# A change to a kernel

A Trainium2 kernel in raw Bass. Each change is traced through the code before it is run; then its result is given, and at the end why.

## The inputs

From the reference program:

~~~python
kernel_name = 'mk_decoder_preln_d1_seqx_r8_fc4bb7'
~~~

The reference program's inputs, by name, type and shape:

~~~text
x: float32 [32, 128, 128]
ctx_1024: float32 [32, 77, 128]
L0_attn_Wq: float32 [128, 128]
L0_attn_bq: float32 [128]
L0_attn_Wk: float32 [128, 128]
L0_attn_bk: float32 [128]
L0_attn_Wv: float32 [128, 128]
L0_attn_bv: float32 [128]
L0_attn_Wo: float32 [128, 128]
L0_attn_bo: float32 [128]
L0_attn_m: float32 [16]
L0_xattn_fm_w: float32 [8, 8]
L0_xattn_fm_b: float32 [8]
L0_xattn_fc_w: float32 [128, 256]
L0_xattn_fc_b: float32 [128]
L0_ffn_router_w: float32 [16, 128]
L0_ffn_gate_up_proj: float32 [16, 128, 256]
L0_ffn_down_proj: float32 [16, 128, 128]
L0_ffn_shared_gate_w: float32 [512, 128]
L0_ffn_shared_up_w: float32 [512, 128]
L0_ffn_shared_down_w: float32 [128, 512]
~~~

## The kernel

This version passes the check below. Parts that the changes do not touch are left out, as marked.

~~~python
import math
from contextlib import ExitStack
import concourse.bass as bass
from concourse import mybir
ALU = mybir.AluOpType
ACT = mybir.ActivationFunctionType
AX = mybir.AxisListType
F32 = mybir.dt.float32
BF16 = mybir.dt.bfloat16
I32 = mybir.dt.int32
U32 = mybir.dt.uint32
P = 128
HEADS, HD = 16, 8
EX = 2 * HD
HALF = HEADS // 2
LN_EPS, L2_EPS = 1e-5, 1e-12
PARTS = 3
Q_PART = (0, 0, 0, 1, 1, 2)
K_PART = (0, 1, 2, 0, 1, 0)
Q_PART = (0, 0, 0, 1, 1, 2)
K_PART = (0, 1, 2, 0, 1, 0)
ROWS = len(Q_PART) * EX
SHIFT_ROWS = ROWS + PARTS
def decoder_layer(nc, t, out):
    B, S, D = t["x"].shape
    KEYS = t["ctx_1024"].shape[1]
    EXPERTS, _, FF3 = t["expert_w"].shape
    FF = FF3 // 3
    SF = t["shared_gateT"].shape[1]
    CH = SF // P
    TOK = B * S
    JP = 4
    NG = B // JP
    GT = JP * S
    JK = JP * KEYS
    JA = 2
    NA = B // JA
    NBUF = 4
    AHEAD = 4
    RING = 8
    TILES = TOK // P + EXPERTS
    SLOTS = TILES * P
    ROW = D + 4
    assert S == D == P and FF == P and HEADS * HD == D and GT == 512
    SCORE_SCALE = float(D) ** -0.5
    UNITS = ((0, 6), (6, 11), (11, 16))
    FIRST_PACK = (("ident", P), ("wqkv", 3 * D), ("bqkv", 3 * D), ("bo", D))
    SECOND_PACK = (("headmask", P), ("wo", D), ("fcb", D), ("signs", 2 * P), ("map_w", 2 * P), ("map_b", 1), ("signcol", 1),
                   ("before", P), ("expert_no", EXPERTS), ("tile_no", TILES), ("token_no", B))
    with ExitStack() as ctx:
        def sb(name, shape, dt=F32):
            return ctx.enter_context(nc.sbuf_tensor(name, shape, dt))
        def arena(name, size):
            start = nc.sbuf_base
            ctx.enter_context(nc.sbuf_tensor(name, [P, size // 4], F32))
            def phase():
                at = [start]
                def place(n, shape, dt=F32):
                    tile = nc.alloc_sbuf_tensor_at(n, shape, dt, offset=at[0])
                    words = 1
                    for d in shape[1:]:
                        words *= d
                    at[0] += -(-words * mybir.dt.size(dt) // 32) * 32
                    assert at[0] <= start + size, (n, at[0] - start)
                    return tile
                return place
            return phase
        def sem(name):
            return ctx.enter_context(nc.semaphore(name))
        bank = [ctx.enter_context(nc.psum_tensor(f"bank{i}", [P, 512], F32)) for i in range(8)]
        qparts = nc.dram_tensor("qparts", (NG, PARTS, EX, HEADS, GT), BF16).ap()
        kparts = nc.dram_tensor("kparts", (NG, PARTS, EX, HEADS, JK), BF16).ap()
        sorted_in = nc.dram_tensor("sorted_in", (SLOTS, ROW), F32).ap()
        routed = nc.dram_tensor("routed", (TOK + SLOTS, D), F32).ap()
# ... lines 75 to 82 left out
        ident, wqkv, bqkv, bo = (packed[n] for n in ("ident", "wqkv", "bqkv", "bo"))
# ... lines 84 to 88 left out
        before = sb("before_b", [P, P], BF16)
# ... lines 90 to 93 left out
        fcw = sb("fcw", [P, 2, D])
# ... lines 95 to 132 left out
        def seqs(tile, g, n=JP):
            return tile[:, bass.ds(g * n, n)]
        def is_first(g):
            return isinstance(g, int) and g == 0
        def wait_on_copy(v, semaphore, value):
            v.wait_ge(semaphore, value)
            v.tensor_copy(carrier[:], eps[:])
        LATE = [(fcw, "fc_wT"), (rw, "router_wT"), (sg, "shared_gateT"), (su, "shared_upT"), (sd, "shared_downT")]
        def sp_phase0(sp):
            sp.dma_start(m_col[:], t["m_col"]).then_inc(s["scale_in"], 16)
            sp.dma_start(xs[:, 0:JP], x_seq(0)).then_inc(x_in[0], 16)
            sp.dma_start(first_pack[:], t["first_pack"]).then_inc(s["const_in"], 16)
            sp.dma_start(seqs(xs, 1), x_seq(1)).then_inc(x_in[1], 16)
            sp.dma_start(second_pack[:], t["second_pack"]).then_inc(s["const2_in"], 16)
        def dve_phase0(v):
            v.memset(eps[:], LN_EPS)
            v.memset(ones_b[:], 1.0)
            v.memset(vals[:, :, :, EX:EX + 1], 1.0).then_inc(s["set"], 1)
            v.wait_ge(s["esc"], 1)
            v.tensor_scalar(inv_scale[:, 1:2], inv_scale[:, 0:1], 1.0, None, ALU.add).then_inc(s["esc_dve"], 1)
            v.wait_ge(s["esc_dve"], 1)
            v.reciprocal(inv_scale[:, 2:3], inv_scale[:, 1:2]).then_inc(s["esc_dve"], 1)
        def dve_constants(v):
            v.wait_ge(s["const_in"], 16)
            v.tensor_copy(ident_b[:], ident[:])
            v.wait_ge(s["const2_in"], 16)
            v.tensor_copy(before[:], before_f[:])
            v.tensor_copy(map_b[:, 0:1], packed["map_b"])
            v.tensor_tensor(map_w[:], map_w[:], signs[:], ALU.mult).then_inc(s["map_ready"], 1)
            v.tensor_tensor(map_b[:, 1:2], packed["map_b"], signcol[:], ALU.mult).then_inc(s["map_ready"], 1)
            v.wait_ge(s["inv_ready"], 1)
        def act_phase0(a):
            a.wait_ge(s["scale_in"], 16)
            a.activation(inv_scale[:, 0:1], m_col[:], ACT.Exp, scale=-1.0).then_inc(s["esc"], 1)
            a.wait_ge(s["esc_dve"], 2)
            a.activation(inv_scale[:, 3:4], inv_scale[:, 2:3], ACT.Exp, scale=-math.log(float(S))).then_inc(s["inv_ready"], 1)
        def x_seq(g):
            return t["x"][bass.ds(g * JP, JP)].rearrange("b p f -> p b f")
# ... lines 171 to 189 left out
        def sp_phase1(sp):
            with sp.Fori(1, NG // 2) as g2:
                for par in range(2):
                    sp.wait_ge(x_in[par], g2 * 16)
                    sp.dma_start(seqs(xs, g2 * 2 + par), x_seq(g2 * 2 + par)).then_inc(x_in[par], 16)
        def loop1(eng, step, after_first=None):
            def group(g2, k):
                if isinstance(g2, int):
                    g = g2 * 2 + k
                    return (g, g % 2, g // 2) if 0 <= g < NG else None
                return (g2 * 2 + k, k % 2, g2 + k // 2)
            def at(g2, k):
                step(group(g2, k + 3), group(g2, k + 2), group(g2, k + 1), group(g2, k))
# ... lines 203 to 211 left out
        def x_of(g, j):
            return xs[:, bass.ds(g * JP + j, 1)].rearrange("p o f -> p (o f)")
        def dve_phase1(v):
            def statistics(g, k, stat, mean):
                for j in range(JP):
                    i = v.bn_stats(ln_stats[k][:, j], x_of(g, j))
                i.then_inc(s[stat], 1)
                wait_on_copy(v, s[stat], g + 1)
                for j in range(JP):
                    i = v.bn_aggr(ln_mv[k][:, j], ln_stats[k][:, j])
                i.then_inc(s[mean], 1)
            def scale_and_bias(g, k, std_s, rstd_s, bias_s):
                v.wait_ge(s[std_s], g + 1)
                v.reciprocal(ln_rstd[k][:], ln_std[k][:]).then_inc(s[rstd_s], 1)
                v.wait_ge(s[rstd_s], g + 1)
                v.scalar_tensor_tensor(out=ln_bias[k][:], in0=ln_mv[k][:, :, 0], scalar=-1.0, in1=ln_rstd[k][:],
                                       op0=ALU.mult, op1=ALU.mult).then_inc(s[bias_s], 1)
            def step(first, front, middle, back):
# ... lines 230 to 244 left out
                if back:
# ... lines 246 to 250 left out
                    wait_on_copy(v, s["x1"], g + 1)
                    statistics(g, 1, "stat2", "mean2")
                    scale_and_bias(g, 1, "std2", "rstd2", "bias2")
                if front:
# ... lines 255 to 266 left out
        def act_phase1(a):
            def deviation(g, k, mean, std_s):
                a.wait_ge(s[mean], g + 1)
                a.activation(ln_std[k][:], ln_mv[k][:, :, 1], ACT.Sqrt, bias=eps[:]).then_inc(s[std_s], 1)
            def normalise(g, k, bias_s, dst, done):
                a.wait_ge(s[bias_s], g + 1)
                for j in range(JP):
                    i = a.activation(dst[:, j], x_of(g, j), ACT.Identity, scale=ln_rstd[k][:, j:j + 1], bias=ln_bias[k][:, j:j + 1])
                i.then_inc(s[done], 1)
            def step(first, front, middle, back):
# ... lines 277 to 280 left out
                if front:
                    g, par, _ = front
                    a.wait_ge(s["xT1p"], g + 1)
                    a.copy(xnT[par][:], bank[0][:]).then_inc(s["xT1"], 1)
                if first:
                    deviation(first[0], 0, "mean1", "std1")
# ... lines 287 to 296 left out
                if middle:
                    g = middle[0]
                    a.wait_ge(s["qTp"], g + 1)
                    a.copy(qT[:], bank[5][:]).then_inc(s["qT1"], 1)
                if back:
                    g = back[0]
                    a.wait_ge(s["xT2p"], g + 1)
                    a.copy(xT[:, bass.ds(g * GT, GT)], bank[7][:]).then_inc(s["xT2"], 1)
                if middle:
                    g = middle[0]
                    a.wait_ge(s["mwp"], g + 1)
                    a.copy(mw[:], bank[6][:]).then_inc(s["mw1"], 1)
            a.wait_ge(s["set"], 1)
            loop1(a, step)
# ... lines 311 to 326 left out
        def pe_phase1(pe):
            def keep_streaming(n):
                for _ in range(n):
                    pe.matmul(bank[0][:, 0:3 * D], ident[:], wqkv[:], start=True, stop=True)
            def step(first, front, middle, back):
                if back:
# ... lines 333 to 335 left out
                    for j in range(JP):
                        i = pe.matmul(bank[7][:, j * P:(j + 1) * P], qT[:, j * P:(j + 1) * P], mw[:, j * P:(j + 1) * P],
                                      start=True, stop=True)
                    i.then_inc(s["yp"], 1)
                if front:
                    g, par, _ = front
                    pe.wait_ge(s["xn1"], g + 1)
                    for j in range(JP):
                        i = pe.transpose(bank[0][:, j * P:(j + 1) * P], xn[par][:, j], ident[:])
                    i.then_inc(s["xT1p"], 1)
                    pe.wait_ge(s["xT1"], g + 1)
                    if not is_first(g):
                        pe.wait_ge(s["qkv1"], g * JP)
                    for j in range(JP):
                        pe.matmul(bank[1 + j][:, 0:3 * D], xnT[par][:, j * P:(j + 1) * P], wqkv[:],
                                  start=True, stop=True).then_inc(s["qkvp"], 1)
                if middle:
                    g, par, _ = middle
                    keep_streaming(2)
                    for j in range(JP):
                        pe.wait_ge(s["qkn1"], g * JP + (j + 1))
                        i = pe.transpose(bank[5][:, j * P:(j + 1) * P], qkv[par][:, j, 0:D], ident[:])
                        if j == JP - 1:
                            i.then_inc(s["qTp"], 1)
                        i = pe.matmul(bank[6][:, j * P:(j + 1) * P], qkv[par][:, j, 2 * D:3 * D], qkv[par][:, j, D:2 * D],
                                      start=True, stop=True)
                    i.then_inc(s["kvp"], 1)
                if back:
# ... lines 364 to 366 left out
                    for j in range(JP):
                        i = pe.transpose(bank[7][:, j * P:(j + 1) * P], xn2[par][:, j], ident[:])
                    i.then_inc(s["xT2p"], 1)
                if middle:
                    g = middle[0]
                    pe.wait_ge(s["mt1"], g + 1)
                    for j in range(JP):
                        i = pe.matmul(bank[6][:, j * P:(j + 1) * P], mt[:, j * P:(j + 1) * P], wo[:], start=True, stop=True)
                    i.then_inc(s["mwp"], 1)
            pe.wait_ge(s["const_in"], 16)
# ... lines 377 to 385 left out
        def loop2(eng, body):
            for par in range(2):
                body(par, par, 0)
            with eng.Fori(1, NG // 2) as g2:
                for par in range(2):
                    body(g2 * 2 + par, par, g2)
        def sp_phase2(sp):
            def ctx_load(g, par):
                sp.dma_start(ctx_s[par][:], t["ctx_1024"][bass.ds(g * JP, JP)].rearrange("b p f -> p b f")).then_inc(c_in[par], 16)
            for par in range(2):
                ctx_load(par, par)
            def sent(par, n):
                for hf in range(2):
                    sp.wait_ge(q_sent[par][hf], n * 16)
                    sp.wait_ge(k_sent[par][hf], n * 16)
            def body(g):
                par = g % 2
                for hf in range(2):
                    sp.wait_ge(s["klo"], g * 2 + (hf + 1))
                    sp.dma_start(kparts[g, :, hf * HD:(hf + 1) * HD].rearrange("a e h t -> (e h) a t"),
                                 kpart[par][hf][:]).then_inc(k_sent[par][hf], 16)
                for hf in range(2):
                    sp.wait_ge(s["qlo"], g * 2 + (hf + 1))
                    sp.dma_start(qparts[g, :, hf * HD:(hf + 1) * HD].rearrange("a e h t -> (e h) a t"),
                                 qpart[par][hf][:]).then_inc(q_sent[par][hf], 16)
# ... lines 411 to 422 left out
        def all_sent(eng, n):
            for par in range(2):
                for hf in range(2):
                    eng.wait_ge(q_sent[par][hf], n * 16)
                    eng.wait_ge(k_sent[par][hf], n * 16)
        def pe_phase2(pe):
            def body(g, par, g2):
                first = is_first(g)
                pe.wait_ge(c_in[par], g2 * 16 + 16)
                for j in range(JP):
                    i = pe.transpose(bank[0][:, j * KEYS:(j + 1) * KEYS], ctx_s[par][:, j], ident[0:KEYS, 0:KEYS])
                i.then_inc(s["ctxTp"], 1)
                pe.wait_ge(s["ctxT"], g + 1)
                if not first:
                    pe.wait_ge(s["khi"], g * 2)
                for hf in range(2):
                    pe.matmul(bank[1 + hf][:, 0:JK], map_w[:, hf], ctxT[:], start=True, stop=True).then_inc(s["zkp"], 1)
                if not first:
                    pe.wait_ge(s["qhi"], g * 2)
                for hf in range(2):
                    pe.matmul(bank[3 + hf][:], map_w[:, hf], xT[:, bass.ds(g * GT, GT)],
                              start=True, stop=True).then_inc(s["zqp"], 1)
                pe.wait_ge(s["kf"], g * 2 + 2)
                if not first:
                    pe.wait_ge(s["v_ready"], g * 2)
                for hf in range(2):
                    for j in range(JP):
                        i = pe.transpose(bank[5 + j // 2][0:KEYS, (j % 2) * 2 * P + hf * P:(j % 2) * 2 * P + (hf + 1) * P],
                                         kf[par][hf][:, j * KEYS:(j + 1) * KEYS], ident[:])
                i.then_inc(s["vp"], 1)
            pe.wait_ge(s["xT2"], NG)
            loop2(pe, body)
        def act_phase2(a):
            def features(g, par, g2, hf, z, f, part, zp, f_done, hi_done, lo, sent):
                a.wait_ge(s[zp], g * 2 + (hf + 1))
                if not (isinstance(g, int) and g < 2):
                    a.wait_ge(s[lo], g * 2 + (hf - 3))
                i = a.activation(f, z, ACT.Exp, bias=map_b[:, hf:hf + 1])
                if f_done is not None:
                    i.then_inc(s[f_done], 1)
                if not (isinstance(g, int) and g < 2):
                    a.wait_ge(sent, g2 * 16)
                a.activation(part[:, 0], z, ACT.Exp, bias=map_b[:, hf:hf + 1]).then_inc(s[hi_done], 1)
            def body(g, par, g2):
                a.wait_ge(s["ctxTp"], g + 1)
                a.copy(ctxT[:], bank[0][:, 0:JK]).then_inc(s["ctxT"], 1)
                for hf in range(2):
                    features(g, par, g2, hf, bank[1 + hf][:, 0:JK], kf[par][hf], kpart[par][hf],
# ... lines 471 to 475 left out
                for jj in range(2):
                    a.copy(vals[:, bass.ds(g * JP + 2 * jj, 2), :, 0:EX],
                           bank[5 + jj][0:KEYS].rearrange("p (j e h) -> p j h e", j=2, e=EX)).then_inc(s["v_ready"], 1)
            a.wait_ge(s["map_ready"], 2)
            loop2(a, body)
        def dve_phase2(v):
            def body(g, par, g2):
                if not is_first(g):
                    v.wait_ge(s["qlo"], g * 2)
                for hf in range(2):
                    v.wait_ge(s["qhi"], g * 2 + (hf + 1))
                    v.tensor_tensor(res_q[hf][:], qf[par][hf], qpart[par][hf][:, 0], ALU.subtract).then_inc(s["qres"], 1)
                for hf in range(2):
                    v.wait_ge(s["qres"], g * 2 + (hf + 1))
                    v.tensor_copy(qpart[par][hf][:, 1], res_q[hf][:]).then_inc(s["qmid"], 1)
                for hf in range(2):
                    v.wait_ge(s["qmid"], g * 2 + (hf + 1))
                    v.tensor_tensor(qpart[par][hf][:, 2], res_q[hf][:], qpart[par][hf][:, 1], ALU.subtract).then_inc(s["qlo"], 1)
            loop2(v, body)
        def pool_phase2(p):
            def body(g, par, g2):
                if not is_first(g):
                    p.wait_ge(s["klo"], g * 2)
                for hf in range(2):
                    p.wait_ge(s["khi"], g * 2 + (hf + 1))
                    p.tensor_tensor(res_k[hf][:], kf[par][hf], kpart[par][hf][:, 0], ALU.subtract).then_inc(s["kres"], 1)
                for hf in range(2):
                    p.wait_ge(s["kres"], g * 2 + (hf + 1))
                    p.tensor_tensor(kpart[par][hf][:, 1], res_k[hf][:], eps_p[:].broadcast_to([P, JK]), ALU.add).then_inc(s["kmid"], 1)
                for hf in range(2):
                    p.wait_ge(s["kmid"], g * 2 + (hf + 1))
                    p.tensor_tensor(kpart[par][hf][:, 2], res_k[hf][:], kpart[par][hf][:, 1], ALU.subtract).then_inc(s["klo"], 1)
# ... lines 508 to 515 left out
        PROBS = 6
        mx = sb3("mx", [P, JA, HEADS])
        mres = sb3("mres_s", [P, JA, HEADS])
        mpart = sb3("mpart", [P, JA, PARTS + 1, HEADS], BF16)
        mT = [sb3(f"mT{i}", [P, S], BF16) for i in range(2)]
        prob = [sb3(f"prob{i}", [KEYS, 4, S]) for i in range(PROBS)]
        avs = sb3("avs_s", [P, 512])
        rden = sb3("rden_s", [P, HEADS])
        avn = sb3("avn_s", [P, HEADS, EX])
        avnT = sb3("avnT", [P, 2 * P])
        LOADS = 16 * (len(Q_PART) + len(K_PART))
        HALF_LOADS = LOADS // 2
        def home(g, j):
            return g // 2 % NBUF, (g % 2) * JA + j
        def loads(g):
            return (g // 2 - 1) * HALF_LOADS
        def shifts(g):
            return (g // 2 + 1) * (16 * JA)
        def load(eng, group, i):
            r = group % NBUF
            landed = early_in[group] if group < 2 else parts_in[i % 2]
            eng.dma_start(qst[r][i:ROWS:len(Q_PART)], qparts[group, Q_PART[i]]).then_inc(landed, 16)
            eng.dma_start(kst[r][i:ROWS:len(K_PART)], kparts[group, K_PART[i]]).then_inc(landed, 16)
        def ones(sp, k):
            sp.dma_start(kst[k][ROWS:SHIFT_ROWS].rearrange("r h k -> r (h k)").bitcast(I32), t["ones"]).then_inc(s["ones_in"], 16)
        def sp_phase3(sp):
            for g in range(NA):
                if g == 1:
                    all_sent(sp, NG // 2)
                    sp.wait_ge(s["vp"], NG)
                    sp.wait_ge(s["ones_in"], 32)
                    for k in range(2, NBUF):
                        ones(sp, k)
                sp.wait_ge(s["mT"], g + 1)
                for j in range(JA):
                    at = j * (PARTS + 1) * HEADS
                    r, c = home(g, j)
                    sp.dma_start(qst[r][ROWS:SHIFT_ROWS, :, c * S:(c + 1) * S], mT[g % 2][at:at + PARTS * HEADS]).then_inc(m_in[g % 2], 16)
        AV_BANK = (4, 5)
        FC, MT = slice(2 * P, 3 * P), slice(3 * P, 3 * P + S // 2)
        STEPS = 4 * B
        def pe_phase3(pe):
            def scores(b, u):
                r, c = home(b // JA, b % JA)
                h0, h1 = UNITS[u]
                n = b * len(UNITS) + u
                if u == 0 and b % JP == 0 and b < 2 * JP:
                    pe.wait_ge(early_in[b // JP], LOADS)
                if u == 0 and b % JP == 0 and b >= 2 * JP:
                    for k in range(2):
                        pe.wait_ge(parts_in[k], loads(b // JA))
                if n >= 2:
                    pe.wait_ge(s["amax"], n - 1)
                for h in range(h0, h1):
                    i = pe.matmul(bank[n % 2][:, (h - h0) * KEYS:(h - h0 + 1) * KEYS],
                                  qst[r][0:ROWS, h, c * S:(c + 1) * S], kst[r][0:ROWS, h, c * KEYS:(c + 1) * KEYS],
                                  start=True, stop=True)
                i.then_inc(s["ap"], 1)
            def turn_shift(g):
                pe.wait_ge(s["mlo"], g + 1)
                if g > 0:
                    pe.wait_ge(s["mT"], g)
                b = g * JA + JA - AHEAD
                if b >= 3:
                    pe.wait_ge(s["x2"], b - 2)
                pe.transpose(bank[7][:, MT].bitcast(BF16), mpart[:].rearrange("p j a h -> p (j a h)"),
                             ident_b[:]).then_inc(s["mTp"], 1)
            def shifted(n):
                b, u = n // 4, n % 4
                g = b // JA
                r, t = home(g, b % JA)
                if u == 0 and b % JA == 0:
                    if g == 4:
                        pe.wait_ge(s["ones_in"], 64)
                    pe.wait_ge(m_in[g % 2], shifts(g))
                if n >= 2:
                    pe.wait_ge(s["expd"], n - 1)
                for c in range(4):
                    h = 4 * u + c
                    i = pe.matmul(bank[2 + n % 2][0:KEYS, c * S:(c + 1) * S],
                                  kst[r][0:SHIFT_ROWS, h, t * KEYS:(t + 1) * KEYS],
                                  qst[r][0:SHIFT_ROWS, h, t * S:(t + 1) * S], start=True, stop=True)
                i.then_inc(s["bp"], 1)
            def attend(n):
                b, u = n // 4, n % 4
                pe.wait_ge(s["expd"], n + 1)
                if u == 0 and b >= 2:
                    pe.wait_ge(s["avs"], b - 1)
                for c in range(4):
                    i = pe.matmul(bank[AV_BANK[b % 2]][32 * c:32 * c + EX + 1, u * P:(u + 1) * P],
                                  vals[:, b, 4 * u + c], prob[n % PROBS][:, c], start=True, stop=True)
                i.then_inc(s["avp"], 1)
            def turn_values(b):
                pe.wait_ge(s["avs"], b + 1)
                if b > 0:
                    pe.wait_ge(s["avn"], b)
                for u in range(4):
                    i = pe.transpose(bank[6][:, u * P:(u + 1) * P], avs[:, u * P:(u + 1) * P], ident[:])
                i.then_inc(s["tavp"], 1)
            def turn_back(b):
                pe.wait_ge(s["avn"], b + 1)
                if b > 0:
                    pe.wait_ge(s["x2"], b)
                pe.wait_ge(s["mT"], min((b + 2 + AHEAD) // JA, NA))
                for k in range(2):
                    i = pe.transpose(bank[7][:, k * P:(k + 1) * P], avn[:, k * HALF:(k + 1) * HALF].rearrange("p h e -> p (h e)"), ident[:])
                i.then_inc(s["t2p"], 1)
            def project(b):
                pe.wait_ge(s["t2"], b + 1)
                for k in range(2):
                    i = pe.matmul(bank[7][:, FC], avnT[:, k * P:(k + 1) * P], fcw[:, k], start=(k == 0), stop=(k == 1))
                i.then_inc(s["fcp"], 1)
            pe.wait_ge(s["ones_in"], 32)
            pe.wait_ge(s["weights_in"], 16 * len(LATE))
            pe.wait_ge(s["v_ready"], 2 * NG)
            for b in range(AHEAD):
                for u in range(len(UNITS)):
                    scores(b, u)
                if b >= JA and b % JA == 0:
                    turn_shift(b // JA - 1)
            for _ in range(5):
                pe.matmul(bank[AV_BANK[0]][:, 0:2 * P], ident[:], fcw[:].rearrange("p k f -> p (k f)"), start=True, stop=True)
            for n in range(STEPS):
                b, u = n // 4, n % 4
                shifted(n)
                if u == 1 and b >= 1:
                    for k in range(4):
                        attend(4 * (b - 1) + k)
                if u != 1 and b + AHEAD < B:
                    scores(b + AHEAD, (0, None, 1, 2)[u])
                if u == 0 and b % JA == 0 and (b + AHEAD) // JA - 1 < NA:
                    turn_shift((b + AHEAD) // JA - 1)
                if u == 2 and b >= 2:
                    turn_back(b - 2)
                if u == 3 and b >= 1:
                    turn_values(b - 1)
                if u == 3 and b >= 2:
                    project(b - 2)
            for k in range(4):
                attend(4 * (B - 1) + k)
            turn_back(B - 2)
            project(B - 2)
            turn_values(B - 1)
            turn_back(B - 1)
            project(B - 1)
        def dve_phase3(v):
            def maxima(b, u):
                h0, h1 = UNITS[u]
                n = b * len(UNITS) + u
                v.wait_ge(s["ap"], n + 1)
                v.tensor_reduce(mx[:, b % JA, h0:h1], bank[n % 2][:, 0:(h1 - h0) * KEYS].rearrange("p (h k) -> p h k", k=KEYS),
                                AX.X, ALU.max, negate=True).then_inc(s["amax"], 1)
            def parts(g):
                v.wait_ge(s["amax"], (g + 1) * (3 * JA))
                if g > 0:
                    v.wait_ge(s["mTp"], g)
                v.tensor_copy(mpart[:, :, 0], mx[:]).then_inc(s["mhi"], 1)
                v.wait_ge(s["mhi"], g + 1)
                v.tensor_tensor(mres[:], mx[:], mpart[:, :, 0], ALU.subtract).then_inc(s["mres"], 1)
                v.wait_ge(s["mres"], g + 1)
                v.tensor_copy(mpart[:, :, 1], mres[:]).then_inc(s["mmid"], 1)
                v.wait_ge(s["mmid"], g + 1)
                v.tensor_tensor(mpart[:, :, 2], mres[:], mpart[:, :, 1], ALU.subtract).then_inc(s["mlo"], 1)
            def divide(b):
                v.wait_ge(s["tavp"], b + 1)
                if b > 0:
                    v.wait_ge(s["x2"], b)
                av = bank[6][:].rearrange("p (h w) -> p h w", w=32)
                v.reciprocal(rden[:], av[:, :, EX:EX + 1].rearrange("p h o -> p (h o)")).then_inc(s["rden"], 1)
                v.wait_ge(s["rden"], b + 1)
                if b > 0:
                    v.wait_ge(s["t2p"], b)
                v.tensor_tensor(avn[:], av[:, :, 0:EX], rden[:].rearrange("p (h o) -> p h o", o=1).broadcast_to([P, HEADS, EX]),
                                ALU.mult).then_inc(s["avn"], 1)
            def add_attention(b):
                v.wait_ge(s["xb2"], b + 1)
                v.wait_ge(s["fcp"], b + 1)
                v.tensor_tensor(xs[:, b], bank[7][:, FC], xs[:, b], ALU.add).then_inc(s["x2"], 1)
            def statistics(b):
                v.bn_stats(stats3[:, b], xs[:, b]).then_inc(s["stat3"], 1)
            v.wait_ge(s["ones_rows"], 1)
            for b in range(AHEAD):
                for u in range(len(UNITS)):
                    maxima(b, u)
                if b % JA == JA - 1:
                    parts(b // JA)
            for b in range(B):
                for u in range(len(UNITS)):
                    if b + AHEAD < B:
                        maxima(b + AHEAD, u)
                if b % JA == JA - 1 and b + AHEAD < B:
                    parts((b + AHEAD) // JA)
                if b >= 2:
                    add_attention(b - 2)
                if b >= 1:
                    divide(b - 1)
                if b >= 2:
                    statistics(b - 2)
            add_attention(B - 2)
            divide(B - 1)
            statistics(B - 2)
            add_attention(B - 1)
            wait_on_copy(v, s["x2"], B)
            statistics(B - 1)
        def act_phase3(a):
            def copy_shift(g):
                a.wait_ge(s["mTp"], g + 1)
                if g >= 2:
                    a.wait_ge(m_in[g % 2], shifts(g - 2))
                a.copy(mT[g % 2][:], bank[7][:, MT].bitcast(BF16)).then_inc(s["mT"], 1)
            def exponentials(n):
                a.wait_ge(s["bp"], n + 1)
                if n >= PROBS:
                    a.wait_ge(s["avp"], n - PROBS + 1)
                a.activation(prob[n % PROBS][:].rearrange("p c t -> p (c t)"), bank[2 + n % 2][0:KEYS], ACT.Exp,
                             scale=SCORE_SCALE).then_inc(s["expd"], 1)
            def copy_values(b):
                a.wait_ge(s["avp"], 4 * b + 4)
                if b > 0:
                    a.wait_ge(s["tavp"], b)
                a.copy(avs[:], bank[AV_BANK[b % 2]][:]).then_inc(s["avs"], 1)
            def copy_back(b):
                a.wait_ge(s["t2p"], b + 1)
                if b > 0:
                    a.wait_ge(s["fcp"], b)
                a.copy(avnT[:], bank[7][:, 0:2 * P]).then_inc(s["t2"], 1)
            for g in range(AHEAD // JA - 1):
                copy_shift(g)
            for n in range(STEPS):
                b, u = n // 4, n % 4
                exponentials(n)
                if u == 0 and b % JA == 0 and (b + AHEAD) // JA - 1 < NA:
                    copy_shift((b + AHEAD) // JA - 1)
                if u == 1 and b >= 1:
                    copy_values(b - 1)
                if u == 2 and b >= 2:
                    copy_back(b - 2)
            copy_values(B - 1)
            copy_back(B - 2)
            copy_back(B - 1)
        def pool_phase3(p):
            def add_bias(b):
                p.tensor_tensor(xs[:, b], xs[:, b], fcb[:], ALU.add).then_inc(s["xb2"], 1)
            p.wait_ge(s["xn2"], NG)
            for b in range(JA):
                add_bias(b)
# ... lines 762 to 775 left out
        N_LG = B * EXPERTS
# ... lines 777 to 810 left out
        def bc(ap, n):
            return ap.rearrange("p (m o) -> p m o", o=1).broadcast_to([P, ap.shape[1], n])
        def rep(ap, n):
            return ap.rearrange("p (o m) -> p o m", o=1).broadcast_to([P, n, ap.shape[1]])
        def dve_phase4(v):
            def step(i):
                steps[0] += 1
                i.then_inc(s["r_step"], 1)
                v.wait_ge(s["r_step"], steps[0])
            steps = [0]
            def gated(g, c):
                v.wait_ge(s["silu"], g * CH + (c + 1))
                v.tensor_tensor(act[c][:], bank[BK_UP[c % 2]][:], s_g[c % 2][:], ALU.mult).then_inc(s["act"], 1)
            def add_down(g, par):
                v.wait_ge(s["downp"], g + 1)
                x_g = seqs(xs, g).rearrange("p j f -> p (j f)")
                v.tensor_tensor(x_g, bank[BK_DOWN[par]][:], x_g, ALU.add).then_inc(s["x3"], 1)
# ... lines 828 to 850 left out
            step(v.scalar_tensor_tensor(out=wrk3, in0=wrk3, scalar=-float(EXPERTS), in1=rep(expert_no[:], B),
                                        op0=ALU.mult, op1=ALU.add))
            step(v.tensor_reduce(low[:], wrk3, AX.X, ALU.min))
            step(v.tensor_tensor(oh3, wrk3, bc(low[:], EXPERTS), ALU.is_equal))
            v.tensor_copy(oh_b[:], oh[:]).then_inc(s["oh"], 1)
# ... lines 856 to 886 left out
            step(v.tensor_reduce(owner_f[:], owner_w[:], AX.X, ALU.add))
            step(v.tensor_scalar(owner_f[:], owner_f[:], float(EXPERTS - 1), None, ALU.min))
            v.tensor_copy(owner[:], owner_f[:]).then_inc(s["etile"], 1)
            for c in range(1, CH):
# ... lines 891 to 900 left out
            def mixed_gated(m):
                v.wait_ge(s["silu"], ALONE * CH + m + 1)
                v.tensor_tensor(act[m % CH][:], bank[MIX_UP][:], s_g[m % 2][:], ALU.mult).then_inc(s["act"], 1)
            def mixed_add(g):
                v.wait_ge(s["downp"], g + 1)
                x_g = seqs(xs, g).rearrange("p j f -> p (j f)")
                v.tensor_tensor(x_g, bank[MIX_DOWN][:], x_g, ALU.add).then_inc(s["x3"], 1)
            def mul(n, r):
                v.wait_ge(s["tsilu"], n + 1)
                v.tensor_tensor(t_act[r % 2][:], bank[2 + r % 2][:, P:2 * P], t_sg[r % 2][:], ALU.mult).then_inc(s["tact"], 1)
            def leave(n, r, k):
                v.wait_ge(s["tyd"], n + 1)
                if n >= RING:
                    v.wait_ge(t_out[r], k * 16)
                v.tensor_copy(t_no[r][:], t_row[r][:, D:D + 1].bitcast(I32))
                v.tensor_copy(t_y[r][:], bank[TILE_DOWN[r % 2]][:, 0:D]).then_inc(s["ty"], 1)
            def body(n, r, k):
                if not last_tile(n, 1):
                    mul(n + 1, (r + 1) % RING)
                leave(n, r, k)
                if mixed(n, 2) is not None:
                    mixed_gated(mixed(n, 2))
                if mixed(n, 5) is not None and mixed(n, 5) % CH == CH - 1:
                    mixed_add(ALONE + mixed(n, 5) // CH)
            mul(0, 0)
# ... lines 926 to 932 left out
        BK_GATE, BK_UP, BK_DOWN = (0, 1), (2, 7), (3, 4)
        BK_LOGITS, BK_LG = (2, 5), 6
        BK_RANK, BK_COUNT = 5, 6
        SCALED = -(-B // (2 * CH - 1))
        ALONE = NG - 2
        PACE = TILES // ((NG - ALONE) * CH)
        MIX_GATE, MIX_UP, MIX_DOWN = 6, 7, 5
        TILE_TURN, TILE_DOWN = 0, (1, 4)
        def loop_shared(eng, body):
            body(0, 0)
            body(1, 1)
            with eng.Fori(1, ALONE // 2) as g2:
                for k in range(2):
                    body(g2 * 2 + k, k)
        def last_tile(n, lead):
            return n >= TILES - lead
        def loop_tiles(body):
            for n in range(TILES):
                body(n, n % RING, n // RING)
        def mixed(n, at):
            return n // PACE if n % PACE == at else None
        def act_phase4(a):
            a.wait_ge(s["mean3"], 1)
            a.activation(std[:], mv[:, :, 1], ACT.Sqrt, bias=eps[:]).then_inc(s["std3"], 1)
            for i in range(NG + 1):
                if i < NG:
                    a.wait_ge(s["hTp"], i + 1)
                    a.copy(xT[:, i * GT:(i + 1) * GT], bank[i % 2][:]).then_inc(s["hT"], 1)
                if i >= 1:
                    a.wait_ge(s["lgp"], i)
                    if i >= 3:
                        a.wait_ge(s["lgtp"], i - 2)
                    a.copy(lgT[(i - 1) % 2][:], bank[BK_LOGITS[i % 2]][0:EXPERTS]).then_inc(s["lgT"], 1)
            a.wait_ge(s["lg"], 1)
            a.activation(score[:], esc[:], ACT.Exp, scale=-1.0).then_inc(s["escore"], 1)
            def shared(g, par):
                for c in range(CH):
                    a.wait_ge(s["gup"], g * CH + (c + 1))
                    if not (is_first(g) and c < 2):
                        a.wait_ge(s["act"], g * CH + (c - 1))
                    a.activation(s_g[c % 2][:], bank[BK_GATE[c % 2]][:], ACT.Silu).then_inc(s["silu"], 1)
                    if isinstance(g, int):
                        n = g * CH + c
                        if n == 1:
                            a.wait_ge(s["sc_ready"], 1)
                            a.wait_ge(s["h_kept"], NG)
                        for b in range(max(n - 1, 0) * SCALED, min(n * SCALED, B)):
                            a.activation(h_rows[:, b, 0:D], h_rows[:, b, 0:D], ACT.Copy, scale=posf[:, b:b + 1]).then_inc(s["rows"], 1)
            loop_shared(a, shared)
            def turned(n, r):
                a.wait_ge(s["tTp"], n + 1)
                a.copy(t_hT[r % 2][:], bank[TILE_TURN][:, 0:P]).then_inc(s["tT"], 1)
            def gated(n, r):
                a.wait_ge(s["tgup"], n + 1)
                a.activation(t_sg[r % 2][:], bank[2 + r % 2][:, 0:P], ACT.Silu).then_inc(s["tsilu"], 1)
            def mixed_silu(m):
                a.wait_ge(s["gup"], ALONE * CH + m + 1)
                a.wait_ge(s["act"], ALONE * CH + m - 1)
                a.activation(s_g[m % 2][:], bank[MIX_GATE][:], ACT.Silu).then_inc(s["silu"], 1)
            def body(n, r, k):
                if not last_tile(n, 2):
                    turned(n + 2, (r + 2) % RING)
                if not last_tile(n, 1):
                    gated(n + 1, (r + 1) % RING)
                if mixed(n, 2) is not None:
                    mixed_silu(mixed(n, 2))
                if n >= 2 and not last_tile(n, RING - 2):
                    load_rows(n + (RING - 2), (r + RING - 2) % RING)
            def load_rows(n, r):
                if n >= RING:
                    a.wait_ge(s["ty"], n - (RING - 1))
                a.dma_start(t_row[r][:], sorted_in[bass.ds(n * P, P)]).then_inc(t_in[r], 16)
# ... lines 1005 to 1011 left out
        def pool_phase4(p):
            p.wait_ge(s["x2"], B)
            p.memset(h_rows[:, :, D:ROW], 0.0).then_inc(s["rows"], 1)
            p.wait_ge(s["rows"], 1)
# ... lines 1016 to 1025 left out
            def body(n, r, k):
                p.wait_ge(s["ty"], n + 1)
                p.indirect_dma_start(out=routed, out_offset=bass.IndirectOffsetOnAxis(ap=t_no[r][:].bitcast(U32), axis=0),
                                     in_=t_y[r][:], in_offset=None).then_inc(t_out[r], 16)
            loop_tiles(body)
        def pe_phase4(pe):
            for i in range(NG + 2):
                if i < NG:
# ... lines 1034 to 1036 left out
                    for j in range(JP):
                        m = pe.transpose(bank[i % 2][:, j * P:(j + 1) * P], xn[i % 2][:, j], ident[:])
                    m.then_inc(s["hTp"], 1)
                if 1 <= i <= NG:
                    pe.wait_ge(s["hT"], i)
                    pe.matmul(bank[BK_LOGITS[i % 2]][0:EXPERTS], rw[:], xT[:, (i - 1) * GT:i * GT], start=True, stop=True).then_inc(s["lgp"], 1)
                if i >= 2:
                    pe.wait_ge(s["lgT"], i - 1)
                    for j in range(JP):
                        b = (i - 2) * JP + j
                        m = pe.transpose(bank[BK_LG][:, b * EXPERTS:(b + 1) * EXPERTS], lgT[i % 2][:, j * P:(j + 1) * P], ident[0:EXPERTS, 0:EXPERTS])
                    m.then_inc(s["lgtp"], 1)
            def down(g, par, c):
                pe.wait_ge(s["act"], g * CH + (c + 1))
                for j in range(JP):
                    i = pe.matmul(bank[BK_DOWN[par]][:, j * D:(j + 1) * D], act[c][:, j * P:(j + 1) * P], sd[:, c],
                                  start=(c == 0 and j == 0), stop=(c == CH - 1), skip_group_check=True)
                if c == CH - 1:
                    i.then_inc(s["downp"], 1)
            def shared(g, par):
                first = is_first(g)
                for c in range(CH):
# ... lines 1059 to 1061 left out
                    pe.matmul(bank[BK_UP[c % 2]][:], su[:, c * P:(c + 1) * P], xT[:, bass.ds(g * GT, GT)],
                              start=True, stop=True).then_inc(s["gup"], 1)
                    if c > 0:
                        down(g, par, c - 1)
                    elif not first:
                        down(g - 1, 1 - par, CH - 1)
                    if first and c == 1:
                        pe.wait_ge(s["oh"], 1)
                        pe.matmul(bank[BK_RANK][:], before[:], oh_b[:], start=True, stop=True)
                        pe.matmul(bank[BK_COUNT][:], ones_b[:], oh_b[:], start=True, stop=True).then_inc(s["rankp"], 1)
            loop_shared(pe, shared)
            down(ALONE - 1, 1, CH - 1)
            def mixed_gate(m):
                pe.wait_ge(s["act"], ALONE * CH + m)
                g = ALONE + m // CH
                pe.matmul(bank[MIX_GATE][:], sg[:, (m % CH) * P:(m % CH + 1) * P], xT[:, g * GT:(g + 1) * GT], start=True, stop=True)
            def mixed_up(m):
                g = ALONE + m // CH
                pe.matmul(bank[MIX_UP][:], su[:, (m % CH) * P:(m % CH + 1) * P], xT[:, g * GT:(g + 1) * GT],
                          start=True, stop=True).then_inc(s["gup"], 1)
            def mixed_down(m):
                g, c = ALONE + m // CH, m % CH
                pe.wait_ge(s["act"], ALONE * CH + m + 1)
                if c == 0:
                    pe.wait_ge(s["x3"], g)
                for j in range(JP):
                    i = pe.matmul(bank[MIX_DOWN][:, j * D:(j + 1) * D], act[c][:, j * P:(j + 1) * P], sd[:, c],
                                  start=(c == 0 and j == 0), stop=(c == CH - 1), skip_group_check=True)
                if c == CH - 1:
                    i.then_inc(s["downp"], 1)
            def turn(n, r, k):
                pe.wait_ge(t_in[r], k * 32 + 32)
                if n >= 1:
                    pe.wait_ge(s["tT"], n)
                i = pe.transpose(bank[TILE_TURN][:, 0:P], t_row[r][:, 0:D], ident[:])
                i.then_inc(s["tTp"], 1)
            def gate_up(n, r):
                pe.wait_ge(s["tT"], n + 1)
                if n >= 2:
                    pe.wait_ge(s["tact"], n - 1)
                if n == 1:
                    pe.wait_ge(s["x3"], ALONE - 1)
                pe.matmul(bank[2 + r % 2][:, 0:P], t_w[r][:, 0:FF], t_hT[r % 2][:], start=True, stop=True)
                pe.matmul(bank[2 + r % 2][:, P:2 * P], t_w[r][:, FF:2 * FF], t_hT[r % 2][:], start=True, stop=True).then_inc(s["tgup"], 1)
            def body(n, r, k):
                if not last_tile(n, 1):
# ... lines 1108 to 1113 left out
                if n == 1:
                    pe.wait_ge(s["x3"], ALONE)
                pe.matmul(bank[TILE_DOWN[r % 2]][:, 0:D], t_act[r % 2][:], t_w[r][:, 2 * FF:FF3], start=True, stop=True).then_inc(s["tyd"], 1)
                if mixed(n, 0) is not None:
                    mixed_gate(mixed(n, 0))
# ... lines 1119 to 1127 left out
            def load_ring(n0, again):
                expert = [sp.value_load(owner[0:1, bass.ds(n0 + r, 1)], min_val=0, max_val=EXPERTS - 1) for r in range(RING)]
                for r in range(RING):
                    if again:
                        sp.wait_ge(s["tyd"], n0 + (r + 1 - RING))
                    sp.dma_start(t_w[r][:], t["expert_w"][bass.ds(expert[r], 1)].rearrange("o h f -> (o h) f")).then_inc(t_in[r], 16)
# ... lines 1134 to 1145 left out
        def store(sp, g):
            sp.wait_ge(s["res_add"], g + 1)
            sp.dma_start(out[g * JP:(g + 1) * JP].rearrange("b p f -> p b f"), xs[:, g * JP:(g + 1) * JP]).then_inc(s["res_out"], 16)
        def sp_fill(sp):
            sp.dma_start(sorted_in.rearrange("(p j) r -> p j r", p=P), t["fill"]).then_inc(s["filled"], 16)
            for dst, name in LATE:
                sp.dma_start(dst[:], t[name]).then_inc(s["weights_in"], 16)
            for k in range(2):
                ones(sp, k)
        def pool_fill(p):
            p.memset(eps_p[:], 0.0)
            p.memset(mpart[:], 0.0).then_inc(s["ones_rows"], 1)
        block = ctx.enter_context(nc.Block())
        @block.sync
        def _(sp):
            sp_phase0(sp)
            sp_phase1(sp)
            sp_fill(sp)
            sp_phase2(sp)
            sp_phase3(sp)
            sp_phase4(sp)
        @block.gpsimd
        def _(p):
            pool_fill(p)
            pool_phase1(p)
            pool_phase2(p)
            pool_phase3(p)
            pool_phase4(p)
        @block.tensor
        def _(pe):
            pe_phase1(pe)
            pe_phase2(pe)
            pe_phase3(pe)
            pe_phase4(pe)
        @block.vector
        def _(v):
            dve_phase0(v)
            dve_phase1(v)
            dve_phase2(v)
            dve_phase3(v)
            dve_phase4(v)
        @block.scalar
        def _(a):
            act_phase0(a)
            act_phase1(a)
            act_phase2(a)
            act_phase3(a)
            act_phase4(a)
def kernel(**inputs):
# ... lines 1195 to 1198 left out
    B, S, D = x.shape
# ... lines 1200 to 1213 left out
    def over_rows(name):
        return np.broadcast_to(np.asarray(inputs[name]), (P, D))
    def number_rows(row):
        return np.tile(np.asarray(row, dtype=f32), (P, 1))
# ... lines 1218 to 1220 left out
    fm_w = np.tile(np.repeat(np.asarray(inputs["L0_xattn_fm_w"]).T, HEADS, axis=1), (HEADS, 2))
# ... lines 1222 to 1234 left out
    for name, a in arrays.items():
        a = np.ascontiguousarray(a)
        feed[f"in_{name}"] = a
        t[name] = nc.dram_tensor(f"in_{name}", a.shape, mybir.dt.from_np(a.dtype), kind="ExternalInput").ap()
    out = nc.dram_tensor("out_x", (B, S, D), F32, kind="ExternalOutput").ap()
# ... lines 1240 to 1243 left out
~~~

## The check

Each version is built for the chip and then run in the instruction-level simulator with its race detector on. The run must end, and the outputs must be finite and agree with the reference within bounds. A version can fail by a data race, a semaphore race, a deadlock, NaN or inf, wrong values, a read of memory that it has not written, or a refusal by the build. The simulator fills memory that was never written with NaN and refuses most reads of bytes that still belong to an earlier tile.

## Change 1, to the kernel above

~~~diff
--- before.py
+++ after.py
@@ -553,6 +553,7 @@
                     sp.dma_start(qst[r][ROWS:SHIFT_ROWS, :, c * S:(c + 1) * S], mT[g % 2][at:at + PARTS * HEADS]).then_inc(m_in[g % 2], 16)
         AV_BANK = (4, 5)
         FC, MT = slice(2 * P, 3 * P), slice(3 * P, 3 * P + S // 2)
+        MT_BANK = AV_BANK[0]
         STEPS = 4 * B
         def pe_phase3(pe):
             def scores(b, u):
@@ -575,10 +576,7 @@
                 pe.wait_ge(s["mlo"], g + 1)
                 if g > 0:
                     pe.wait_ge(s["mT"], g)
-                b = g * JA + JA - AHEAD
-                if b >= 3:
-                    pe.wait_ge(s["x2"], b - 2)
-                pe.transpose(bank[7][:, MT].bitcast(BF16), mpart[:].rearrange("p j a h -> p (j a h)"),
+                pe.transpose(bank[MT_BANK][:, MT].bitcast(BF16), mpart[:].rearrange("p j a h -> p (j a h)"),
                              ident_b[:]).then_inc(s["mTp"], 1)
             def shifted(n):
                 b, u = n // 4, n % 4
@@ -601,6 +599,8 @@
                 pe.wait_ge(s["expd"], n + 1)
                 if u == 0 and b >= 2:
                     pe.wait_ge(s["avs"], b - 1)
+                if u == 0 and b % JA == 0:
+                    pe.wait_ge(s["mT"], min((b + AHEAD) // JA, NA))
                 for c in range(4):
                     i = pe.matmul(bank[AV_BANK[b % 2]][32 * c:32 * c + EX + 1, u * P:(u + 1) * P],
                                   vals[:, b, 4 * u + c], prob[n % PROBS][:, c], start=True, stop=True)
@@ -616,7 +616,6 @@
                 pe.wait_ge(s["avn"], b + 1)
                 if b > 0:
                     pe.wait_ge(s["x2"], b)
-                pe.wait_ge(s["mT"], min((b + 2 + AHEAD) // JA, NA))
                 for k in range(2):
                     i = pe.transpose(bank[7][:, k * P:(k + 1) * P], avn[:, k * HALF:(k + 1) * HALF].rearrange("p h e -> p (h e)"), ident[:])
                 i.then_inc(s["t2p"], 1)
@@ -634,7 +633,7 @@
                 if b >= JA and b % JA == 0:
                     turn_shift(b // JA - 1)
             for _ in range(5):
-                pe.matmul(bank[AV_BANK[0]][:, 0:2 * P], ident[:], fcw[:].rearrange("p k f -> p (k f)"), start=True, stop=True)
+                pe.matmul(bank[AV_BANK[1]][:, 0:2 * P], ident[:], fcw[:].rearrange("p k f -> p (k f)"), start=True, stop=True)
             for n in range(STEPS):
                 b, u = n // 4, n % 4
                 shifted(n)
@@ -643,14 +642,16 @@
                         attend(4 * (b - 1) + k)
                 if u != 1 and b + AHEAD < B:
                     scores(b + AHEAD, (0, None, 1, 2)[u])
+                if u == 0 and b >= 2:
+                    turn_values(b - 2)
+                if u == 0 and b >= 3:
+                    project(b - 3)
                 if u == 0 and b % JA == 0 and (b + AHEAD) // JA - 1 < NA:
                     turn_shift((b + AHEAD) // JA - 1)
                 if u == 2 and b >= 2:
                     turn_back(b - 2)
-                if u == 3 and b >= 1:
-                    turn_values(b - 1)
-                if u == 3 and b >= 2:
-                    project(b - 2)
+            turn_values(B - 2)
+            project(B - 3)
             for k in range(4):
                 attend(4 * (B - 1) + k)
             turn_back(B - 2)
@@ -703,14 +704,16 @@
                 for u in range(len(UNITS)):
                     if b + AHEAD < B:
                         maxima(b + AHEAD, u)
+                    if u == 0 and b >= 2:
+                        divide(b - 2)
+                    if u == 0 and b >= 3:
+                        add_attention(b - 3)
+                        statistics(b - 3)
                 if b % JA == JA - 1 and b + AHEAD < B:
                     parts((b + AHEAD) // JA)
-                if b >= 2:
-                    add_attention(b - 2)
-                if b >= 1:
-                    divide(b - 1)
-                if b >= 2:
-                    statistics(b - 2)
+            divide(B - 2)
+            add_attention(B - 3)
+            statistics(B - 3)
             add_attention(B - 2)
             divide(B - 1)
             statistics(B - 2)
@@ -722,7 +725,7 @@
                 a.wait_ge(s["mTp"], g + 1)
                 if g >= 2:
                     a.wait_ge(m_in[g % 2], shifts(g - 2))
-                a.copy(mT[g % 2][:], bank[7][:, MT].bitcast(BF16)).then_inc(s["mT"], 1)
+                a.copy(mT[g % 2][:], bank[MT_BANK][:, MT].bitcast(BF16)).then_inc(s["mT"], 1)
             def exponentials(n):
                 a.wait_ge(s["bp"], n + 1)
                 if n >= PROBS:
~~~

### Trace

1. The diff in order.
 - `MT_BANK = AV_BANK[0]` names bank 4.
 - `turn_shift`: output moves from bank 7 to bank 4, columns `MT` = 384 to 447; the `x2` wait goes.
 - `attend`: a new `mT` wait at u == 0 for even b.
 - `turn_back`: its `mT` wait goes.
 - The five warm-up matmuls move from bank 4 to bank 5.
 - PE loop: `turn_values(b - 2)` and `project(b - 3)` move to u == 0; a tail `turn_values(B - 2)`, `project(B - 3)` is added.
 - DVE loop: `divide(b - 2)`, then `add_attention(b - 3)`, `statistics(b - 3)`, after the u == 0 maxima; a tail is added. Semaphores `tavp`, `x2`, `avn`, `fcp`.
 - `copy_shift`: reads bank 4.

2. New operand. `mpart` has JA * 4 * 16 = 128 columns, so the bf16 transpose yields 128 two-byte elements, which is 64 fp32 words: columns 384 to 447 bitcast to BF16. The run has unit step, even length and a 4-byte start. The Trainium skill's PSUM page says each element then lands at its own address. ACT reads the same range in the same bank. The operand is sound.

3. Can `turn_shift` overwrite live values in bank 4? `attend` of even b writes columns u * 128 onward, so its u = 3 part covers 384 to 511. At b = 2, `turn_shift(2)` follows `turn_values(0)`, which waits `avs` >= 1, so `copy_values(0)` has finished reading bank 4. At b = 4, `turn_values(2)` waits `avs` >= 3 before `turn_shift(3)`. At b = 0, nothing has been attended. The line `pe.wait_ge(s["avs"], b + 1)` closes it.

4. Can the next `attend` destroy the shift before ACT copies it? `attend(0)` waits `mT` >= min(4 // 2, NA) = 2, which counts `copy_shift(0)` and `copy_shift(1)`. `attend` for b = 2 waits 3, matching g = 2 issued at b = 2. For the last even b, the minimum with NA caps the count at the number of shifts that exist. Odd b uses bank 5 and needs no such wait. The new `attend` wait closes it. Both copies lie early enough in ACT's order: `copy_shift(1)` at n = 0, and `copy_shift(2)` at n = 8, while `attend` of b = 2 comes at n = 13.

5. Does the start of phase 3 meet a phase 2 reader of bank 4 or 5? PE waits `v_ready` >= 2 * NG first. Those increments sit on ACT's last copies from banks 5 and 6, and the feature code is partly left out, though its printed call precedes them in `body`; ACT is a strict FIFO queue by the skill's tensor engine page. `turn_shift(0)` additionally waits `mlo` >= 1. The warm-up matmuls touch bank 5, whose first later writer is `attend` for b = 1 on the same engine. Nothing is found here.

6. Bank 7 after the move. The two removed waits, `x2` in `turn_shift` and `mT` in `turn_back`, guarded the shift's share of bank 7. Only `turn_back` (0 to 255), `project` (256 to 383), ACT's `copy_back` and DVE's `add_attention` remain there. `turn_back(b)` still waits `x2` >= b, and `project(b)` waits `t2` >= b + 1. Those keep PE, ACT and DVE apart.

7. PE and ACT at the moved places, first trips. At b = 2, u = 0, `turn_values(0)` needs `avs` >= 1; ACT issues `copy_values(0)` at b = 1, u = 1, after `attend(0..3)`, so it is reachable. DVE's `divide(0)` then meets `tavp` >= 1, skips its b > 0 waits, and raises `avn` to 1. `turn_back(0)` at b = 2, u = 2 passes, and `copy_back(0)` raises `t2` to 1. At b = 3, u = 0, `turn_values(1)` needs `avs` >= 2 and `avn` >= 1: both are met, so `tavp` becomes 2. `project(0)` needs `t2` >= 1: met, `fcp` = 1.

8. DVE at b = 3. The order is `maxima(7, 0)`, `divide(1)`, `add_attention(0)`, `statistics(0)`. Is every wait of `divide(1)` met by something before it? Its lines are:
 - `v.wait_ge(s["tavp"], b + 1)`: needs 2, met by step 7.
 - `if b > 0: v.wait_ge(s["x2"], b)`: needs `x2` >= 1.
 The printed increment of `x2` is in `add_attention`: `v.tensor_tensor(xs[:, b], bank[7][:, FC], xs[:, b], ALU.add).then_inc(s["x2"], 1)`. At this point, no `add_attention` has been issued: at b = 2 the guard `b >= 3` is false, and at b = 3 the call stands after `divide(1)`. So `x2` is 0 and its first increment lies behind the wait, on the same queue.

9. Was that count satisfiable before? In the old order, trip b ran `add_attention(b - 2)` and then `divide(b - 1)`, which waits `x2` >= b - 1. Additions 0 to b - 2 make exactly b - 1. The new order lags the addition by one more than the division: at trip b, `divide(b - 2)` wants b - 2 additions, while only 0 to b - 4 have run, which is b - 3. It is one short on every trip from b = 3. The diff leaves `divide` unchanged.

10. Can another engine raise `x2`? `turn_back` only waits on it, and pool_phase4 waits `x2` >= B, which equals one increment for each of the B additions. Part of pool_phase3 is left out, but a further increment there would break that count. With `S == 128`, NG a count of groups of four, and loops reaching `NG // 2` beyond 1, B exceeds 3, so the trip b = 3 exists.

11. How the stall spreads. DVE stops in `divide(1)`, so `avn` stays 1. PE reaches b = 3, u = 2, where `turn_back(1)` waits `avn` >= 2 and stops. `maxima(7, 1)` never runs, so `amax` stops too. ACT then waits for `bp` and `t2p`, and SP for `mT`. The tail repeats the same order, `divide(B - 2)` ahead of `add_attention(B - 3)`, but it is never reached.

12. Weighing. The bank 4 sharing is closed by `avs` and the new `mT` wait. The self-wait on `x2` in DVE's queue does not depend on timing: it occurs on every schedule, at trip 3 of phase 3, before any output of the layer exists. The forecast is a hang.

Verdict before the run: it deadlocks (chance of passing: 3 in 100).

### Result

The version deadlocked.

~~~text
DeadlockException: Deadlock detected!
simulate(): machine quiescent with 6 timeline(s) still parked — deadlock:
  Core 0: DVE waits for an instruction of its own.
  The program has branches, so an instruction said to be still to come may never run.
  Core 0: DVE is stuck at I-6090 (Reciprocal, kernel.py:685): x2 (Sem178) is 0 and must be >= 1. DVE I-6096 (TensorTensor, kernel.py:694) would add 1, but comes 4 instructions after this wait, on the same engine; 31 more instructions would add to it.
  Core 0: SP is stuck at I-371 (DMACopy, kernel.py:553): mT (Sem164) is 3 and must be >= 4. ACT I-7755 (TensorCopy, kernel.py:728) would add 1, but comes 7 instructions after I-7745, where ACT is stuck; 12 more instructions would add to it.
  Core 0: ACT is stuck at I-7745 (EventSemaphore, just before kernel.py:744): t2p (Sem175) is 1 and must be >= 2. PE I-2516 (Matmult, kernel.py:620) would add 1, but comes 2 instructions after I-2514, where PE is stuck; 30 more instructions would add to it.
  Core 0: PL is stuck at I-1360 (EventSemaphore, just before kernel.py:537): bp (Sem165) is 15 and must be >= 16. PE I-2521 (Matmult, kernel.py:593) would add 1, but comes 6 instructions after I-2514, where PE is stuck; 112 more instructions would add to it.
  Core 0: PE is stuck at I-2514 (EventSemaphore, just before kernel.py:620): avn (Sem174) is 1 and must be >= 2. DVE I-6093 (TensorTensor, kernel.py:689) would add 1, but comes 2 instructions after I-6090, where DVE is stuck; 30 more instructions would add to it.
~~~

## Trying a fix

Steps 8 and 9 found it: the Reciprocal of `divide(1)` (I-6090) needs `x2` >= 1, and its raiser I-6096 stands 4 instructions later. Swapping alone fits: that wait also shields `statistics`, which must stay last. The tail needs the same order.

~~~diff
--- before.py
+++ after.py
@@ -705,13 +705,14 @@
                     if b + AHEAD < B:
                         maxima(b + AHEAD, u)
+                    if u == 0 and b >= 3:
+                        add_attention(b - 3)
                     if u == 0 and b >= 2:
                         divide(b - 2)
                     if u == 0 and b >= 3:
-                        add_attention(b - 3)
                         statistics(b - 3)
                 if b % JA == JA - 1 and b + AHEAD < B:
                     parts((b + AHEAD) // JA)
+            add_attention(B - 3)
             divide(B - 2)
-            add_attention(B - 3)
             statistics(B - 3)
             add_attention(B - 2)
~~~

Additions 0 to b - 3 now precede `divide(b - 2)`, giving the b - 2 that it waits for; the tail gets B - 2. `project(b - 3)` needs only `t2` from the previous trip, so no new cycle arises. `statistics(b - 3)` reads `xs` behind the `x2` wait. The remaining risk is the shift's stay in bank 4, whose stale rows `copy_values` also copies, and the left-out Pool lines. Chance of passing: 87 in 100.

The patched version passed the check.

The run confirms that `add_attention` ahead of `divide` cures the fault; it was not run on a chip. "Swapping alone fits" is too strong: a wait on `x2` before `statistics` and a lower count in `divide` could also serve. "needs only `t2`" omits that `project(b - 3)` queues behind `turn_values(b - 2)`. The patch gives up dividing before that addition. The tail's swap was not tested alone.

## Why change 1 failed

The rule, from the code: where a wait cannot reach its count without an increment from its own in-order queue, that increment has to be issued ahead of the wait. Before the change, `add_attention(b - 2)` stood ahead of `divide(b - 1)`. The Trainium skill's tensor engine page calls VectorE strict FIFO, so a chip would hang too (not run).

The trace in hindsight. Step 8 decided it, and step 9's recount, one short from b = 3, holds. Step 9's remark that the addition lags the division by one more is true of the old order too (`add_attention(b - 2)`, `divide(b - 1)`); both calls moved by one trip, and what changed is which of them comes first in the trip.

Step 11 is false where it says "ACT then waits for `bp` and `t2p`": `exponentials(14)` needs `bp` >= 15, and the message shows 15, so ACT passes it and waits only for `t2p` >= 2. The queue waiting for `bp` >= 16 is PL, which the step does not name.

Step 10 reasoned around left-out `pool_phase3` lines; the message settles it, with one increment in I-6096 and 31 more, 32 in all, and `x2` at 0; its `avn` line gives 32 divisions too (one done, I-6093 and 30 more), so the additions account for every increment of `x2`. Step 5 leans on the partly left-out phase 2 `body`, and the pass of the patched version bears it out.

No step named what the stall hid: `statistics(b - 3)` stood directly behind `add_attention(b - 3)`, whose result in `xs` it reads, with no wait between. The patched version has the `x2` wait of `divide(b - 2)` there, as the old order had; no run tested that point alone.

To carry over. When calls on one in-order queue are moved to other trips or change places within a trip, recount each semaphore that one of them waits on and another raises, at the first trip where the wait is active and in the tail; then look for what else that wait was ordering.
